# Graph-network kernel: output tail folded into the last diffusion step, hand-over between layers rescheduled, larger one-hot loop unroll

A Trainium2 kernel in raw Bass, reviewed for correctness before it was run.

## The reference

~~~python
import numpy as np
import jax
import jax.numpy as jnp
def _softmax(x, axis=-1):
    return jax.nn.softmax(x, axis=axis)
def _gelu(x):
    return jax.nn.gelu(x, approximate=True)
def _silu(x):
    return jax.nn.silu(x)
def _sigmoid(x):
    return jax.nn.sigmoid(x)
def _layernorm(x, axis=-1, eps=1e-05):
    m = jnp.mean(x, axis=axis, keepdims=True)
    v = jnp.var(x, axis=axis, keepdims=True)
    return (x - m) / jnp.sqrt(v + eps)
def _scatter_add(tgt, idx, src, axis=0):
    return tgt.at[idx].add(src)
def _segment_sum(src, seg, n):
    return jax.ops.segment_sum(src, seg, n)
kernel_name = 'mk_gnn_preln_d2_gnn_r32_c5fe02'
def setup_inputs(seed: int=0):
    np.random.seed(seed)
    _w = jnp.asarray
    def _rec_inputs():
        import jax
        import jax.numpy as jnp
        _gk = jax.random.key(seed)
        x = -0.0003713 + 1 * jax.random.normal(jax.random.fold_in(_gk, 1), (3125, 128), jnp.float32)
        src = jax.random.randint(jax.random.fold_in(_gk, 2), (50000,), 0, 3125, jnp.int32)
        dst = jnp.minimum((3125 * jax.random.uniform(jax.random.fold_in(_gk, 3), (50000,)) ** 2.0).astype(jnp.int32), 99999)
        _o = jnp.argsort(dst, stable=True)
        src = src[_o]
        dst = dst[_o]
        return (x, src, dst)
    x, src, dst = _rec_inputs()
    def _L0_gnn_setup():
        import jax, jax.numpy as jnp
        import numpy as np
        N_NODES = 3125
        N_EDGES = 20000
        IN_FEATS = 128
        OUT_FEATS = 128
        key = jax.random.key(seed)
        k1, k2, k3, k4, k5 = jax.random.split(key, 5)
        feature = jax.random.normal(k1, (N_NODES, IN_FEATS), dtype=jnp.float32)
        src = jax.random.randint(k2, (N_EDGES,), 0, N_NODES, dtype=jnp.int64)
        dst = jax.random.randint(k3, (N_EDGES,), 0, N_NODES, dtype=jnp.int64)
        bound = 1.0 / np.sqrt(IN_FEATS)
        W = jax.random.uniform(k4, (OUT_FEATS, IN_FEATS), minval=-bound, maxval=bound, dtype=jnp.float32)
        b = jax.random.uniform(k5, (OUT_FEATS,), minval=-bound, maxval=bound, dtype=jnp.float32)
        return {'feature': feature, 'src': src, 'dst': dst, 'W': W, 'b': b}
    _L0_gnn_all = _L0_gnn_setup()
    _L0_gnn_in = {k: v for k, v in _L0_gnn_all.items() if k in ('W', 'b')}
    del _L0_gnn_all
    def _L1_gnn_setup():
        import jax, jax.numpy as jnp
        import numpy as np
        N_NODES = 50000
        N_EDGES = 25000
        IN_DIM = 128
        HID = 128
        TIME = 6.0
        STEPS = 12
        key = jax.random.key(seed)
        ks = jax.random.split(key, 8)
        gat_out = jax.random.normal(ks[0], (N_NODES, IN_DIM), dtype=jnp.float32)
        edge_index = jax.random.randint(ks[1], (2, N_EDGES), 0, N_NODES, dtype=jnp.int64)
        W_in = jax.random.normal(ks[2], (IN_DIM, HID), dtype=jnp.float32) * (1.0 / np.sqrt(IN_DIM))
        b_in = jnp.zeros((HID,), dtype=jnp.float32)
        W1 = jax.random.normal(ks[3], (HID, 2 * HID), dtype=jnp.float32) * (1.0 / np.sqrt(HID))
        b1 = jnp.zeros((2 * HID,), dtype=jnp.float32)
        W2 = jax.random.normal(ks[4], (2 * HID, HID), dtype=jnp.float32) * (1.0 / np.sqrt(2 * HID))
        b2 = jnp.zeros((HID,), dtype=jnp.float32)
        clearance = jnp.full((1,), 0.1, dtype=jnp.float32)
        return {'gat_out': gat_out, 'edge_index': edge_index, 'W_in': W_in, 'b_in': b_in, 'W1': W1, 'b1': b1, 'W2': W2, 'b2': b2, 'clearance': clearance}
    _L1_gnn_all = _L1_gnn_setup()
    _L1_gnn_in = {k: v for k, v in _L1_gnn_all.items() if k in ('W_in', 'b_in', 'W1', 'b1', 'W2', 'b2', 'clearance')}
    del _L1_gnn_all
    return {'x': x, 'src': src, 'dst': dst, 'L0_gnn_W': _L0_gnn_in['W'], 'L0_gnn_b': _L0_gnn_in['b'], 'L1_gnn_W_in': _L1_gnn_in['W_in'], 'L1_gnn_b_in': _L1_gnn_in['b_in'], 'L1_gnn_W1': _L1_gnn_in['W1'], 'L1_gnn_b1': _L1_gnn_in['b1'], 'L1_gnn_W2': _L1_gnn_in['W2'], 'L1_gnn_b2': _L1_gnn_in['b2'], 'L1_gnn_clearance': _L1_gnn_in['clearance']}
def reference(x, src, dst, L0_gnn_W, L0_gnn_b, L1_gnn_W_in, L1_gnn_b_in, L1_gnn_W1, L1_gnn_b1, L1_gnn_W2, L1_gnn_b2, L1_gnn_clearance):
    import jax
    import jax.numpy as jnp
    def _L0_gnn_ref(feature, src, dst, W, b):
        import jax, jax.numpy as jnp
        import numpy as np
        N_NODES = 3125
        N_EDGES = 20000
        IN_FEATS = 128
        OUT_FEATS = 128
        msgs = feature[src]
        h = jax.ops.segment_sum(msgs, dst, num_segments=N_NODES)
        return h @ W.T + b
    def _L1_gnn_ref(gat_out, edge_index, W_in, b_in, W1, b1, W2, b2, clearance):
        import jax, jax.numpy as jnp
        import numpy as np
        N_NODES = 50000
        N_EDGES = 25000
        IN_DIM = 128
        HID = 128
        TIME = 6.0
        STEPS = 12
        N = gat_out.shape[0]
        dt = TIME / STEPS
        src, dst = (edge_index[0], edge_index[1])
        h = jnp.tanh(gat_out @ W_in + b_in)
        deg = jax.ops.segment_sum(jnp.ones((src.shape[0],), dtype=h.dtype), dst, num_segments=N)
        deg = jnp.clip(deg, 1.0, None)[:, None]
        decay = jax.nn.relu(clearance)
        def step(h, _):
            agg = jax.ops.segment_sum(h[src], dst, num_segments=N) / deg
            diff = jnp.tanh(jax.nn.gelu(agg @ W1 + b1, approximate=False) @ W2 + b2)
            h = h + (diff - decay * h) * dt
            return (h, None)
        h, _ = jax.lax.scan(step, h, None, length=STEPS)
        return h
    edge_index = jnp.stack([src, dst])
    h = jnp.maximum(_layernorm(x, axis=-1), 0.0)
    x = x + _L0_gnn_ref(h, src, dst, L0_gnn_W, L0_gnn_b)
    h = jnp.maximum(_layernorm(x, axis=-1), 0.0)
    x = x + _L1_gnn_ref(h, edge_index, L1_gnn_W_in, L1_gnn_b_in, L1_gnn_W1, L1_gnn_b1, L1_gnn_W2, L1_gnn_b2, L1_gnn_clearance)
    return x
_drawn_inputs = setup_inputs
def setup_inputs(seed=0):
    import zlib
    import numpy as np
    out = dict(_drawn_inputs(seed))
    spreads = {'L1_gnn_b_in': (0.0, 0.1), 'L1_gnn_b1': (0.0, 0.1), 'L1_gnn_b2': (0.0, 0.1)}
    factors = {'L0_gnn_b': 6.317}
    for name, (base, spread) in spreads.items():
        noise = np.random.default_rng([zlib.crc32(name.encode()), seed]).standard_normal(out[name].shape)
        drawn = base * np.exp(spread * noise) if base else spread * noise
        out[name] = jnp.asarray(drawn.astype(out[name].dtype))
    for name, factor in factors.items():
        out[name] = (out[name] * factor).astype(out[name].dtype)
    return out
~~~

## The kernel before

This version passed the check below.

Parts that the change does not touch are left out, as marked.

~~~python
from contextlib import ExitStack
import concourse.bass as bass
from concourse import mybir
ALU = mybir.AluOpType
ACT = mybir.ActivationFunctionType
AX = mybir.AxisListType
F32 = mybir.dt.float32
F16 = mybir.dt.float16
I32 = mybir.dt.int32
P = 128
STEPS = 12
DT = 6.0 / STEPS
EPS = 1e-5
LN_SCALE = 2.0 ** 11
J = 7
CAP = 3
CHAINS = 16
MARK = 2.0 ** 11
CH = 512
ds = bass.ds
def wait(eng, sem, value):
    if not (isinstance(value, int) and value <= 0):
# ... lines 23 to 34 left out
def graph_layers_kernel(nc, x, src, dst, W0, b0, W_in, b_in, W1, b1, W2, b2, clearance, out):
    N, D = x.shape
    E = src.shape[0]
    HID = W1.shape[1]
    KT = -(-N // P)
    LASTK = N - (KT - 1) * P
    NF = N // CH
    TAIL = N - NF * CH
    TPC = CH // P
    ROUNDS = -(-E // (P * CHAINS))
    EC = ROUNDS * CHAINS
    NPAD = N + N % 2
    WJ = -(-N // J)
    WJE = WJ + WJ % 2
    B = KT * J
    BS = B + B % 2
    SLOTS = B * CAP
    SETS = CHAINS // 4
    NCH = NF + 1
    PW = KT * 2 * D
    assert E % EC == 0 and D == P and HID == 2 * D and NF * TPC == KT - 1 and TAIL == LASTK
    rdeg_dram = nc.dram_tensor("rdeg_scratch", [WJ * J], F32, kind="Internal").ap()
    ln_dram = nc.dram_tensor("ln_scratch", [P, PW], F16, kind="Internal").ap()
    w_max_dram = nc.dram_tensor("w_max_scratch", [P * 3], F32, kind="Internal").ap()
    x1_dram = nc.dram_tensor("x1_scratch", [N, D], F32, kind="Internal").ap()
    def node_rows(dram, j):
        if isinstance(j, int) and j == NF:
            return dram[NF * CH:N, :]
        return dram[ds(j * CH, CH), :].rearrange("(a p) d -> p a d", p=P)
    with ExitStack() as ctx:
        def sb(name, shape, dt=F32):
            return ctx.enter_context(nc.sbuf_tensor(name, shape, dt))
        def sem(name):
            return ctx.enter_context(nc.semaphore(name))
# ... lines 69 to 86 left out
        decay = sb("decay", [P, 2])
        bound = sb("bound", [P, STEPS + 1])
        scale = sb("scale", [P, STEPS + 1])
        unscale = sb("unscale", [P, STEPS + 1])
        step_scale = sb("step_scale", [P, 2])
        gelu_scale = sb("gelu_scale", [P, STEPS])
        w_max = sb("w_max", [P, 9])
        mlp_unscale = sb("mlp_unscale", [P, 3])
        mlp_scale = sb("mlp_scale", [P, 3])
        out_unscale = sb("out_unscale", [P, 1])
        stat = sb("stat", [P, 8, TPC])
        overflow = sb("overflow", [P, 1], I32)
        def carver(region, dt, limit):
            at = [0]
            def carve(n, view=None):
                words = n if dt == F32 else n + n % 2
                start, at[0] = at[0], at[0] + words
                assert at[0] <= limit
                return region[:, start:start + n]
            return carve
        carve_f32 = carver(state, F32, KT * P)
        carve_f16 = carver(parts, F16, PW)
        def carve_f16_from_state(n):
            return carve_f32(-(-n // 2)).bitcast(F16)[:, 0:n]
        psum = ctx.enter_context(nc.psum_tensor("psum", [P, 8, CH], F32))
        ps = [psum[:, i, :] for i in range(8)]
# ... lines 113 to 122 left out
        def chain_tiles(i, r):
            if isinstance(r, int):
                return bucket_oh[:, 2 * i:2 * i + 2, r, 0:B]
            return bucket_oh[:, 2 * i:2 * i + 2, ds(r, 1), 0:B].rearrange("p q o b -> p q (o b)")
        x_all = adj[:, EC * BS:EC * BS + 2 * KT * D].bitcast(F32).rearrange("p (k d) -> p k d", k=KT)
        ln_sum, ln_neg_mean, ln_sq, ln_var, ln_root, ln_inv, ln_tmp = (
            adj[:, EC * BS + 2 * KT * (D + i):EC * BS + 2 * KT * (D + i + 1)].bitcast(F32) for i in range(7))
        one_column = carve_f16(2 * P)
        sum_in_row = [one_column[:, P - j:2 * P - j] for j in range(J)]
        all_ones, flag_f16 = carve_f16(P), carve_f16(1)
        ratio = mid
        rank_by_chain = rank.rearrange("p (q r) -> p q r", r=ROUNDS)
        hidden_f16 = hidden[:, :, :].rearrange("p a n -> p (a n)").bitcast(F16)
        scratch_f16, diff_f16, agg_f16 = (v[:, :].bitcast(F16) for v in (scratch, diff, agg))
        code_f16 = agg_f16[:, CH:CH + EC]
        RING = 4
        TURN = 4 * RING
        SLE = SLOTS + SLOTS % 2
        slot_oh = [hidden_f16[:, i * SLE:i * SLE + SLOTS] for i in range(3)] + [scratch_f16[:, 0:SLOTS]]
        ln_squares = hidden[:, 0, :].rearrange("p (b d) -> p b d", d=D)
        w1_f32 = hidden[:, 1, 0:HID]
        w2_f32 = hidden[:, 1, HID:2 * HID].rearrange("p (h d) -> p h d", h=2)
        w_max_all = scratch[:, 0:P * 3]
        row_low = [agg_f16[:, i * P:(i + 1) * P] for i in range(RING)]
        row_mid = [agg_f16[:, (RING + i) * P:(RING + i + 1) * P] for i in range(RING)]
        mid_oh = [hidden_f16[:, i * WJE:i * WJE + WJ] for i in range(4)] + [scratch_f16[:, i * WJE:i * WJE + WJ] for i in range(2)] + \
                 [diff_f16[:, 0:WJ]]
        src_oh = [agg_f16[:, i * P:(i + 1) * P] for i in range(J)]
        distance = [diff_f16[:, WJE + i * P:WJE + (i + 1) * P] for i in (0, 1, 2, 0, 1, 2, 3)]
        s_edges, s_w, s_fill, s_iota, s_id, s_const = (sem("s_edges"), sem("s_w"), sem("s_fill"), sem("s_iota"),
                                                       sem("s_id"), sem("s_const"))
        s_cd, s_w0t, s_codes = sem("s_cd"), sem("s_w0t"), sem("s_codes")
        s_tri, s_xall = sem("s_tri"), sem("s_xall")
        PROWS = E // EC
# ... lines 157 to 241 left out
        BY_DVE = (CHAINS - 4) * ROUNDS
        RTURN = 5
# ... lines 244 to 247 left out
        UNROLL = 10
        s_wm, s_wmout, s_wmall = sem("s_wm"), sem("s_wmout"), sem("s_wmall")
        with nc.Block() as block:
# ... lines 251 to 379 left out
            def _(act):
                act.wait_ge(s_xall, 32)
                for k in range(KT):
                    wait(act, s_ln0, k - TPC + 1)
                    nc.scalar.activation(ln_squares[:, k % TPC, :], x_all[:, k, :], ACT.Copy,
                                         accum_out=ln_sum[:, k:k + 1]).then_inc(s_ln0, 1)
# ... lines 386 to 391 left out
                for k in range(KT):
                    act.wait_ge(s_ln0, KT + 2 + k + (KT - TPC if k >= TPC else 0))
                    nc.scalar.activation(ln_squares[:, k % TPC, :], x_all[:, k, :], ACT.Square,
                                         accum_out=ln_sq[:, k:k + 1]).then_inc(s_ln0, 1)
# ... lines 396 to 425 left out
        CUT = [(0, SLOTS // 2), (SLOTS // 2, SLOTS)]
        with nc.Block() as block:
            @block.vector
            def _(dve):
                with dve.Fori(0, EC // TURN) as g:
                    for v in range(TURN):
# ... lines 432 to 435 left out
                        nc.vector.tensor_scalar(slot_oh[u], iota_slot, code[:, ds(c, 1)], None, ALU.is_equal)\
                            .then_inc(s_soh, 1)
                dve.wait_ge(s_sused, RING + EC)
                for h in range(2):
                    for i, (a, b) in enumerate(CUT):
                        nc.vector.tensor_copy(table[:, h, a:b], ps[2 * h + i][:, 0:b - a])
            @block.tensor
            def _(pe):
                pe.sem_inc(s_sused, RING)
                def products(g, first=False, final=False):
                    for v in range(TURN):
                        u = v % RING
                        pe.wait_ge(s_soh, g * TURN + v + 1)
                        for h, rows in ((0, row_low), (1, row_mid)):
                            if h == 1:
                                pe.wait_ge(s_smid, g * TURN + v + 1)
                            for i, (a, b) in enumerate(CUT):
                                last = nc.tensor.matmul(ps[2 * h + i][:, 0:b - a], rows[u], slot_oh[u][:, a:b],
# ... lines 454 to 471 left out
        KTURN = 5
        assert KT % KTURN == 0
        DEG = ps[J][:, 0:WJ]
        TPK = J * CAP
# ... lines 476 to 540 left out
        BPE = -(-N // CH)
# ... lines 542 to 545 left out
        with nc.Block() as block:
            @block.sync
            def _(sp):
                with overflowed(sp):
                    sp.dma_start(ln_dram[:, :], parts[:, PW:2 * PW]).then_inc(g_saved, 16)
                    sp.wait_ge(g_fill, 2)
                    for dram, tile in ((src, src_g), (dst, dst_g)):
# ... lines 553 to 555 left out
                    sp.wait_ge(g_saved, 16)
                    sp.dma_start(parts[:, PW:2 * PW], ln_dram[:, :]).then_inc(g_back, 16)
                    sp.wait_ge(g_back, 16)
            @block.gpsimd
# ... lines 560 to 572 left out
            def _(dve):
                with overflowed(dve):
# ... lines 575 to 578 left out
                    dve.wait_ge(g_edge_f, 2)
                    nc.vector.tensor_scalar(dst_f, dst_f, float(-(N // 2)), None, ALU.add).then_inc(g_edge_f, 1)
                    dve.wait_ge(g_edge_f, 3)
                    dve.sem_inc(s_evac, 1)
                    with dve.Fori(0, KT) as k:
# ... lines 584 to 590 left out
                        dve.wait_ge(s_oh, (k + 1) * EC)
                        nc.vector.tensor_scalar(src_f, src_f, float(-P), None, ALU.add).then_inc(s_rel, 1)
                        dve.wait_ge(s_rel, k + 1)
                        dve.wait_ge(s_ohused, 2 + (k + 1) * EC)
# ... lines 595 to 628 left out
        def layernorm(nc, link, sqrt_ready, root_ready, act_n, eng, xt, xc, sq, a, p):
# ... lines 630 to 636 left out
            link(nc.vector.tensor_reduce(sums, sq, AX.X, ALU.add))
            nc.vector.tensor_scalar(var, sums, 1.0 / D, EPS, ALU.mult, ALU.add).then_inc(sqrt_ready, 1)
            eng.wait_ge(sqrt_ready, act_n)
            eng.wait_ge(root_ready, act_n)
# ... lines 641 to 653 left out
        def parts4(t, j, h, a, p):
            v = parts[0:p, ds(parity(t) * PW + j * TPC * 2 * D, a * 2 * D)].rearrange("p (a h d) -> p a h d", a=a, h=2)
            return v[:, :, h, :]
        def tiled(t, a, p):
            return t[0:p, 0:a * D].rearrange("p (a d) -> p a d", a=a)
        x_buf = hidden[:, 0, :]
        xc_buf = hidden[:, 1, :]
        sq_buf = scratch
        def aggregate(eng, bank, t, j, wait_parts=None, between=None):
            w = width(j)
            for k in range(KT):
                if wait_parts is not None:
                    wait_parts(k)
                for h in range(2):
# ... lines 668 to 688 left out
        with nc.Block() as block:
            @block.sync
            def _(sp):
                for j in range(NCH):
                    a, p = (1, TAIL) if j == NF else (TPC, P)
                    wait(sp, s_x1, j)
                    sp.dma_start(tiled(x_buf, a, p) if j < NF else x_buf[0:p, 0:D], node_rows(x, j)).then_inc(s_xin1, 16)
                    sp.wait_ge(s_x1, j + 1)
                    sp.dma_start(node_rows(x1_dram, j), tiled(x1_buf, a, p) if j < NF else x1_buf[0:p, 0:D])\
# ... lines 698 to 708 left out
            def _(pool):
                pool.memset(parts[:, (KT - 1) * 2 * D:KT * 2 * D], 0.0).then_inc(s_pad, 1)
                pool.memset(state[:, N:KT * P], 0.0).then_inc(s_pad, 1)
            @block.tensor
            def _(pe):
                def product(j):
                    a, p = (1, TAIL) if j == NF else (TPC, P)
                    pe.wait_ge(s_sum, j + 1)
                    wait(pe, s_x1, j)
# ... lines 718 to 720 left out
                    last.then_inc(s_y, 1)
                def normed_to_features(j):
                    a, p = (1, TAIL) if j == NF else (TPC, P)
                    pe.wait_ge(s_ln, j + 1)
                    wait(pe, s_lntc, j)
# ... lines 726 to 728 left out
                    last.then_inc(s_lnt, 1)
                def input_product(j):
                    w = width(j)
                    pe.wait_ge(s_lntc, j + 1)
                    wait(pe, s_st, j)
                    nc.tensor.matmul(ps[4][:, 0:w], w_in[:, :], lnt_buf[:, 0:w], start=True, stop=True).then_inc(s_in, 1)
                def state_to_nodes(j):
                    a, p = (1, TAIL) if j == NF else (TPC, P)
                    pe.wait_ge(s_st, j + 1)
                    if j == NF:
                        pe.wait_ge(s_pad, 2)
                    wait(pe, s_lo, j)
                    for i in range(a):
                        last = nc.tensor.transpose(ps[5][:, i * D:(i + 1) * D],
                                                   state[:, j * CH + i * P:j * CH + (i + 1) * P], ident[:, :])
                    last.then_inc(s_stt, 1)
                for j in range(NCH):
                    def between(k, j=j):
                        if j >= 1 and k == 2:
                            product(j - 1)
                        if j >= 2 and k == 4:
                            normed_to_features(j - 2)
                        if j >= 2 and k == 9:
                            input_product(j - 2)
                        if j >= 2 and k == 16:
                            state_to_nodes(j - 2)
                    wait(pe, s_sum, j - 1)
                    aggregate(pe, sum_bank(j), 1, j, between=between).then_inc(s_g, 1)
                def wait_parts(k):
                    if k % TPC == 0:
                        pe.wait_ge(s_lo, k // TPC + 1)
                def last_chunks(k):
                    for at, part_of, j in ((1, normed_to_features, NF - 1), (2, product, NF), (6, input_product, NF - 1),
                                           (12, state_to_nodes, NF - 1), (19, normed_to_features, NF),
                                           (21, input_product, NF), (23, state_to_nodes, NF)):
                        if k == at:
                            part_of(j)
                aggregate(pe, ps[0], 0, 0, wait_parts, last_chunks).then_inc(t_agg, 1)
            @block.scalar
            def _(act):
                def root(j):
                    a, p = (1, TAIL) if j == NF else (TPC, P)
                    act.wait_ge(s_var1, j + 1)
                    nc.scalar.activation(stat[0:p, 3, 0:a], stat[0:p, 2, 0:a], ACT.Sqrt).then_inc(s_root1, 1)
                def features(j):
                    w = width(j)
                    act.wait_ge(s_lnt, j + 1)
                    wait(act, s_in, j)
                    nc.scalar.activation(lnt_buf[:, 0:w], ps[3][:, 0:w], ACT.Copy).then_inc(s_lntc, 1)
                def second_input(j):
                    w = width(j)
                    a, p = (1, TAIL) if j == NF else (TPC, P)
                    act.wait_ge(s_in, j + 1)
                    nc.scalar.activation(state[:, j * CH:j * CH + w], ps[4][:, 0:w], ACT.Tanh,
                                         bias=b_in_col[:, :]).then_inc(s_st, 1)
                    act.wait_ge(s_stt, j + 1)
                    if j == NF - 1:
                        act.wait_ge(s_rdegout, 16)
                    nc.scalar.activation(parts4(0, j, 0, a, p), tiled(ps[5], a, p), ACT.Copy,
                                         scale=scale[0:p, 0:1]).then_inc(s_hi, 1)
                for j in range(NCH):
# ... lines 790 to 797 left out
            def _(dve):
                link = Chain(dve, s_cf)
                def sums(j):
                    w = width(j)
                    dve.wait_ge(s_g, j + 1)
# ... lines 803 to 805 left out
                def normed(j):
                    a, p = (1, TAIL) if j == NF else (TPC, P)
                    dve.wait_ge(s_y, j + 1)
                    dve.wait_ge(s_xin1, 16 * (j + 1))
                    wait(dve, s_x1out, 16 * j)
                    link(nc.vector.tensor_tensor(tiled(x1_buf, a, p), tiled(ps[2], a, p), tiled(x_buf, a, p), ALU.add))
                    nc.vector.tensor_tensor(
                        tiled(x1_buf, a, p), tiled(x1_buf, a, p),
                        b0_row[0:p, :].rearrange("p (o d) -> p o d", o=1).broadcast_to([p, a, D]), ALU.add)\
                        .then_inc(s_x1, 1)
                    dve.wait_ge(s_x1, j + 1)
                    wait(dve, s_lnt, j)
                    layernorm(nc, link, s_var1, s_root1, j + 1, dve, tiled(x1_buf, a, p), tiled(xc_buf, a, p),
                              tiled(sq_buf, a, p), a, p)
                    nc.vector.tensor_scalar(tiled(xc_buf, a, p), tiled(xc_buf, a, p), 0.0, None, ALU.max)\
                        .then_inc(s_ln, 1)
                def low_halves(j):
                    a, p = (1, TAIL) if j == NF else (TPC, P)
                    dve.wait_ge(s_hi, j + 1)
                    nc.vector.scalar_tensor_tensor(parts4(0, j, 1, a, p), tiled(ps[5], a, p), scale[0:p, 0:1],
                                                   parts4(0, j, 0, a, p), ALU.mult, ALU.subtract).then_inc(s_lo, 1)
                nc.vector.tensor_scalar(rdeg_rows, DEG[0:J, :], 1.0, None, ALU.max).then_inc(s_degmax, 1)
                dve.wait_ge(s_degmax, 1)
                nc.vector.reciprocal(rdeg_rows, rdeg_rows).then_inc(s_rdeg, 1)
                sums(0)
                for j in range(NCH):
                    normed(j)
                    if j >= 1:
                        low_halves(j - 1)
                    if j < NF:
                        sums(j + 1)
                low_halves(NF)
        (t_aggs, t_ahi, t_alo, t_hid, t_gelu, t_hhi, t_hlo, t_out, t_tanh, t_cs, t_state, t_shi, t_slo, t_tr,
         t_parts, t_rdeg, t_x1, t_fin, t_store, t_scale, t_pad) = (
            sem("t_aggs"), sem("t_ahi"), sem("t_alo"), sem("t_hid"), sem("t_gelu"), sem("t_hhi"),
            sem("t_hlo"), sem("t_out"), sem("t_tanh"), sem("t_cs"), sem("t_state"), sem("t_shi"), sem("t_slo"),
            sem("t_tr"), sem("t_parts"), sem("t_rdeg"), sem("t_x1"), sem("t_fin"), sem("t_store"), sem("t_scale"),
            sem("t_pad"))
        OUTB, TRB = ps[5], ps[6]
        LAST = STEPS - 1
        hidden_lo = hidden[:, 1, :].bitcast(F16)
        state_f16 = hidden[:, 0, :].bitcast(F16)
        TE = TAIL + TAIL % 2
        small_f16 = room[:, 4 * TAIL:4 * P].bitcast(F16)
        full = Buffers(
            agg=agg[:, :],
            agg_half=[scratch_f16[:, h * CH:(h + 1) * CH] for h in range(2)],
            hid=[hidden[:, 0, :], diff[:, :]],
            hid_half=[[agg_f16[:, i * CH:(i + 1) * CH], hidden_lo[:, i * CH:(i + 1) * CH]] for i in range(2)],
            diff=diff[:, :],
            state_half=[state_f16[:, h * CH:(h + 1) * CH] for h in range(2)],
            hid_banks=[ps[3], ps[4]])
        tail = Buffers(
            agg=room[:, 0:TAIL],
            agg_half=[small_f16[:, i * TE:i * TE + TAIL] for i in range(2)],
            hid=[room[:, i * TAIL:(i + 1) * TAIL] for i in (1, 2)],
            hid_half=[[small_f16[:, (2 + 2 * i + h) * TE:(2 + 2 * i + h) * TE + TAIL] for h in range(2)]
                      for i in range(2)],
            diff=room[:, 3 * TAIL:4 * TAIL],
            state_half=[small_f16[:, 6 * TE + h * P:6 * TE + (h + 1) * P] for h in range(2)],
            hid_banks=[ps[7][:, 0:TAIL], ps[7][:, P:P + TAIL]])
        def bufs(j):
            return tail if j == NF else full
        def agg_bank(j):
            return ps[2] if j == NF else ps[j % 2]
        def shape_of(j):
            return (1, TAIL) if j == NF else (TPC, P)
        def state_cols(j, i=0, n=None):
            return state[:, ds(j * CH + i * P, width(j) if n is None else n)]
        HALVES = ((0, 0), (1, 0), (0, 1))
        with nc.Block() as block:
            @block.sync
            def _(sp):
                def step(t):
                    for j in range(NF):
                        if j >= 1:
                            sp.wait_ge(t_aggs, t * NCH + j)
                        elif not isinstance(t, int):
                            sp.wait_ge(t_aggs, t * NCH - 1)
                        sp.dma_start(rdeg[:, :], rdeg_of(j)).then_inc(t_rdeg, 16)
                step(0)
                with sp.Fori(1, STEPS) as t:
                    step(t)
                for j in range(NCH):
                    a, p = shape_of(j)
                    if j == 0:
                        sp.wait_ge(t_gelu, 2 * STEPS * NCH)
                    else:
                        sp.wait_ge(t_fin, j)
                    sp.dma_start(tiled(scratch, a, p) if j < NF else scratch[0:p, 0:D], node_rows(x1_dram, j)).then_inc(t_x1, 16)
                    sp.wait_ge(t_fin, j + 1)
                    sp.dma_start(node_rows(out, j), tiled(rdeg, a, p) if j < NF else rdeg[0:p, 0:D]).then_inc(t_store, 16)
                sp.wait_ge(t_store, 16 * NCH)
            @block.gpsimd
            def _(pool):
                for h in range(2):
                    pool.memset(tail.state_half[h], 0.0).then_inc(t_pad, 1)
            @block.tensor
            def _(pe):
                def chunk_sum(t, j, wait_parts=None, between=None):
                    n = t * NCH + j
                    if not (isinstance(n, int) and n < 2):
                        wait(pe, t_aggs, n - 1)
                    aggregate(pe, agg_bank(j), t, j, wait_parts, between).then_inc(t_agg, 1)
                def project_up(t, j):
                    n = t * NCH + j
                    w = width(j)
                    wait(pe, t_alo, n + 1)
                    wait(pe, t_gelu, 2 * (n - NF) if j == NF else 2 * n)
                    for half in range(2):
                        for i, (hw, ha) in enumerate(HALVES):
# ... lines 917 to 920 left out
                def project_down(t, j):
# ... lines 922 to 924 left out
                    for half in range(2):
                        wait(pe, t_hlo, 2 * n + 1 + half)
                        for i, (hw, ha) in enumerate(HALVES):
                            last = nc.tensor.matmul(OUTB[:, 0:w], w2_half[hw][:, half, :],
                                                    bufs(j).hid_half[half][ha][:, 0:w],
                                                    start=(half == 0 and i == 0), stop=(half == 1 and i == 2))
                    last.then_inc(t_out, 1)
                def to_nodes(t, j):
                    n = t * NCH + j
                    wait(pe, t_slo, n + 1)
                    if j == NF and isinstance(t, int):
                        pe.wait_ge(t_pad, 2)
                    wait(pe, t_parts, n)
                    for i in range(shape_of(j)[0]):
                        for h in range(2):
                            last = nc.tensor.transpose(TRB.bitcast(F16)[:, (2 * i + h) * D:(2 * i + h + 1) * D],
                                                       bufs(j).state_half[h][:, i * P:(i + 1) * P], ident_f16[:, :])
                    last.then_inc(t_tr, 1)
                def to_nodes_last(j):
                    n = LAST * NCH + j
                    wait(pe, t_state, n + 1)
                    if j >= 1:
                        wait(pe, t_fin, j)
                    else:
                        wait(pe, t_parts, LAST * NCH)
                    for i in range(shape_of(j)[0]):
                        last = nc.tensor.transpose(TRB[:, i * D:(i + 1) * D], state_cols(j, i, P), ident[:, :])
                    last.then_inc(t_tr, 1)
                def middle(t, final=False):
                    for j in range(1, NCH):
                        def between(k, j=j):
                            if k == MID[0]:
                                project_up(t, j - 1)
                            if k == MID[1]:
                                project_down(t, j - 1)
                            if k == MID[2] and not final:
                                to_nodes(t, j - 1)
                        chunk_sum(t, j, between=between if j < NF else None)
                def bridge(t):
                    def wait_parts(k):
                        if k == 0:
                            wait(pe, t_parts, t * NCH + NF - 1)
                        if k == (NF - 1) * TPC:
                            wait(pe, t_parts, t * NCH + NF)
                        if k == NF * TPC:
                            wait(pe, t_parts, (t + 1) * NCH)
                    def between(k):
                        for at, part_of, j in zip(BRIDGE, (project_up, project_up, project_down, project_down,
                                                           to_nodes, to_nodes), (NF - 1, NF) * 3):
                            if k == at:
                                part_of(t, j)
                    chunk_sum(t + 1, 0, wait_parts, between)
                MID = (5, 12, 21)
                BRIDGE = (0, 3, 8, 12, 16, 19)
                middle(0)
                bridge(0)
                with pe.Fori(0, (LAST - 1) // 2) as pair:
                    for t in (pair * 2 + 1, pair * 2 + 2):
                        middle(t)
                        bridge(t)
                middle(LAST, True)
                for part_of in (project_up, project_down):
                    for j in (NF - 1, NF):
                        part_of(LAST, j)
                for j in range(NCH):
                    to_nodes_last(j)
            @block.scalar
            def _(act):
                def gelu(t, j):
                    n = t * NCH + j
                    w = width(j)
                    if j < NF:
                        wait(act, t_tr, min(n, LAST * NCH) if isinstance(t, int) else n)
                        wait(act, t_state, n)
                    for half in range(2):
                        wait(act, t_hid, 2 * n + 2 if j == NF else 2 * n + 1 + half)
                        nc.scalar.activation(bufs(j).hid[half][:, 0:w], bufs(j).hid_banks[half][:, 0:w], ACT.Gelu,
                                             bias=b1_col[:, half:half + 1], scale=step_scale[:, 0:1]).then_inc(t_gelu, 1)
                def tanh(t, j):
                    n = t * NCH + j
# ... lines 1005 to 1008 left out
                def split_nodes(t, j):
                    n = t * NCH + j
                    a, p = shape_of(j)
                    wait(act, t_tr, n + 1)
                    nc.scalar.activation(parts[0:p, ds(parity(t + 1) * PW + j * TPC * 2 * D, a * 2 * D)],
                                         TRB.bitcast(F16)[0:p, 0:a * 2 * D], ACT.Copy).then_inc(t_parts, 1)
                def step(t, final=False):
                    for j in range(NF - 1):
                        gelu(t, j)
                        tanh(t, j)
                        if not final:
                            split_nodes(t, j)
                    for part_of in (gelu, tanh, split_nodes)[:2 if final else 3]:
                        for j in (NF - 1, NF):
                            part_of(t, j)
                step(0)
                with act.Fori(0, (LAST - 1) // 2) as pair:
                    step(pair * 2 + 1)
                    step(pair * 2 + 2)
                step(LAST, True)
            @block.vector
            def _(dve):
                def mean(t, j):
                    n = t * NCH + j
                    w = width(j)
                    b = bufs(j)
                    r = rdeg_tail if j == NF else rdeg
                    wait(dve, t_agg, n + 1)
                    if j < NF:
                        wait(dve, t_rdeg, 16 * (t * NF + j + 1))
                    wait(dve, t_out, n - NF if j == NF else n)
                    nc.vector.tensor_tensor(b.agg[:, 0:w], agg_bank(j)[:, 0:w], r[:, 0:w], ALU.mult).then_inc(t_aggs, 1)
                    wait(dve, t_aggs, n + 1)
# ... lines 1042 to 1045 left out
                def split_hidden(t, j):
# ... lines 1047 to 1049 left out
                    for half in range(2):
                        wait(dve, t_gelu, 2 * n + 1 + half)
                        nc.vector.tensor_scalar(b.hid_half[half][0][:, 0:w], b.hid[half][:, 0:w], mlp_scale[:, 1:2],
                                                None, ALU.mult).then_inc(t_hhi, 1)
                        wait(dve, t_hhi, 2 * n + 1 + half)
                        nc.vector.scalar_tensor_tensor(b.hid_half[half][1][:, 0:w], b.hid[half][:, 0:w],
                                                       mlp_scale[:, 1:2], b.hid_half[half][0][:, 0:w],
                                                       ALU.mult, ALU.subtract).then_inc(t_hlo, 1)
                def update(t, j, final):
                    n = t * NCH + j
                    w = width(j)
                    b = bufs(j)
                    wait(dve, t_tanh, n + 1)
                    nc.vector.scalar_tensor_tensor(b.diff[:, 0:w], state_cols(j), decay[:, 1:2], b.diff[:, 0:w],
                                                   ALU.mult, ALU.add).then_inc(t_cs, 1)
                    wait(dve, t_cs, n + 1)
                    nc.vector.scalar_tensor_tensor(state_cols(j), b.diff[:, 0:w], DT, state_cols(j),
                                                   ALU.mult, ALU.add).then_inc(t_state, 1)
                    if not final:
                        wait(dve, t_state, n + 1)
                        if j == NF and isinstance(t, int):
                            dve.wait_ge(t_pad, 2)
                        nc.vector.tensor_scalar(b.state_half[0][:, 0:w], state_cols(j), step_scale[:, 1:2], None,
                                                ALU.mult).then_inc(t_shi, 1)
                        wait(dve, t_shi, n + 1)
                        nc.vector.scalar_tensor_tensor(b.state_half[1][:, 0:w], state_cols(j), step_scale[:, 1:2],
                                                       b.state_half[0][:, 0:w], ALU.mult, ALU.subtract)\
                            .then_inc(t_slo, 1)
                def finish(j):
                    a, p = shape_of(j)
                    wait(dve, t_tr, LAST * NCH + j + 1)
                    wait(dve, t_x1, 16 * (j + 1))
                    if j >= 1:
                        wait(dve, t_store, 16 * j)
                    nc.vector.tensor_tensor(tiled(rdeg, a, p), tiled(scratch, a, p), tiled(TRB, a, p), ALU.add)\
                        .then_inc(t_fin, 1)
                def step(t, final=False):
                    wait(dve, t_gelu, t * 2 * NCH)
                    wait(dve, t_slo, t * NCH)
                    nc.vector.tensor_copy(step_scale[:, 0:1], gelu_scale[:, ds(t, 1)])
                    nc.vector.tensor_copy(step_scale[:, 1:2], scale[:, ds(t + 1, 1)]).then_inc(t_scale, 1)
                    wait(dve, t_scale, t + 1)
                    mean(t, 0)
                    for j in range(1, NF):
                        split_hidden(t, j - 1)
                        update(t, j - 1, final)
                        mean(t, j)
                    mean(t, NF)
                    for j in (NF - 1, NF):
                        split_hidden(t, j)
                    for j in (NF - 1, NF):
                        update(t, j, final)
                step(0)
                with dve.Fori(0, (LAST - 1) // 2) as pair:
                    step(pair * 2 + 1)
                    step(pair * 2 + 2)
                step(LAST, True)
                for j in range(NCH):
                    finish(j)
_INS = ['x', 'src', 'dst', 'L0_gnn_W', 'L0_gnn_b', 'L1_gnn_W_in', 'L1_gnn_b_in', 'L1_gnn_W1', 'L1_gnn_b1', 'L1_gnn_W2',
        'L1_gnn_b2', 'L1_gnn_clearance']
def kernel(**inputs):
    import numpy as _np
    import concourse.bacc as _bacc
    from concourse import mybir as _mybir
    from concourse.bass_utils import run_bass_kernel_spmd as _run
    nc = _bacc.Bacc("TRN2", target_bir_lowering=False, num_devices=1)
    arrays, args = {}, []
    for name in _INS:
        a = _np.ascontiguousarray(inputs[name])
        arrays[f"in_{name}"] = a
        args.append(nc.dram_tensor(f"in_{name}", a.shape, _mybir.dt.from_np(a.dtype), kind="ExternalInput").ap())
    shape = inputs['x'].shape
    args.append(nc.dram_tensor("out_0", shape, _mybir.dt.float32, kind="ExternalOutput").ap())
    graph_layers_kernel(nc, *args)
    r = _run(nc, [arrays], core_ids=[0])
    return r.results[0]["out_0"]
~~~

## The change

The change shortens the ends of phases where engines wait on each other. The layer-1 output, x1 plus the final state, is now finished chunk by chunk during the last step: all of x1 is prefetched into the half of `parts` that the last step does not read, the sum is made in place, and each chunk is stored while later chunks still compute. In the layer before, the last transposes and the last chunk's sums are moved so that aggregation is not held back. The bridge slots between steps are shifted, and the one-hot loop unrolls 40 columns per trip instead of 16.

~~~diff
--- before.py
+++ after.py
@@ -135,9 +135,9 @@
         hidden_f16 = hidden[:, :, :].rearrange("p a n -> p (a n)").bitcast(F16)
         scratch_f16, diff_f16, agg_f16 = (v[:, :].bitcast(F16) for v in (scratch, diff, agg))
         code_f16 = agg_f16[:, CH:CH + EC]
         RING = 4
-        TURN = 4 * RING
+        TURN = 10 * RING
         SLE = SLOTS + SLOTS % 2
         slot_oh = [hidden_f16[:, i * SLE:i * SLE + SLOTS] for i in range(3)] + [scratch_f16[:, 0:SLOTS]]
         ln_squares = hidden[:, 0, :].rearrange("p (b d) -> p b d", d=D)
         w1_f32 = hidden[:, 1, 0:HID]
@@ -749,18 +749,19 @@
                         if j >= 2 and k == 4:
                             normed_to_features(j - 2)
                         if j >= 2 and k == 9:
                             input_product(j - 2)
-                        if j >= 2 and k == 16:
+                        if j >= 2 and k == 16 and j < NF:
                             state_to_nodes(j - 2)
                     wait(pe, s_sum, j - 1)
                     aggregate(pe, sum_bank(j), 1, j, between=between).then_inc(s_g, 1)
                 def wait_parts(k):
                     if k % TPC == 0:
                         pe.wait_ge(s_lo, k // TPC + 1)
                 def last_chunks(k):
-                    for at, part_of, j in ((1, normed_to_features, NF - 1), (2, product, NF), (6, input_product, NF - 1),
-                                           (12, state_to_nodes, NF - 1), (19, normed_to_features, NF),
+                    for at, part_of, j in ((8, state_to_nodes, NF - 2), (10, normed_to_features, NF - 1),
+                                           (11, product, NF), (12, input_product, NF - 1),
+                                           (18, state_to_nodes, NF - 1), (20, normed_to_features, NF),
                                            (21, input_product, NF), (23, state_to_nodes, NF)):
                         if k == at:
                             part_of(j)
                 aggregate(pe, ps[0], 0, 0, wait_parts, last_chunks).then_inc(t_agg, 1)
@@ -829,11 +830,13 @@
                 nc.vector.reciprocal(rdeg_rows, rdeg_rows).then_inc(s_rdeg, 1)
                 sums(0)
                 for j in range(NCH):
                     normed(j)
+                    if j == NF - 1:
+                        sums(NF)
                     if j >= 1:
                         low_halves(j - 1)
-                    if j < NF:
+                    if j < NF - 1:
                         sums(j + 1)
                 low_halves(NF)
         (t_aggs, t_ahi, t_alo, t_hid, t_gelu, t_hhi, t_hlo, t_out, t_tanh, t_cs, t_state, t_shi, t_slo, t_tr,
          t_parts, t_rdeg, t_x1, t_fin, t_store, t_scale, t_pad) = (
@@ -871,31 +874,43 @@
         def shape_of(j):
             return (1, TAIL) if j == NF else (TPC, P)
         def state_cols(j, i=0, n=None):
             return state[:, ds(j * CH + i * P, width(j) if n is None else n)]
+        x1_all = parts[:, 0:PW].bitcast(F32).rearrange("p (k d) -> p k d", k=KT)
+        def x1_of(j):
+            a, p = shape_of(j)
+            return x1_all[0:p, j * TPC:j * TPC + a, :]
         HALVES = ((0, 0), (1, 0), (0, 1))
         with nc.Block() as block:
             @block.sync
             def _(sp):
-                def step(t):
-                    for j in range(NF):
+                def load_rdeg(t, j):
                         if j >= 1:
                             sp.wait_ge(t_aggs, t * NCH + j)
                         elif not isinstance(t, int):
                             sp.wait_ge(t_aggs, t * NCH - 1)
                         sp.dma_start(rdeg[:, :], rdeg_of(j)).then_inc(t_rdeg, 16)
+                def step(t):
+                    for j in range(NF):
+                        load_rdeg(t, j)
                 step(0)
-                with sp.Fori(1, STEPS) as t:
+                with sp.Fori(1, LAST) as t:
                     step(t)
-                for j in range(NCH):
+                sp.wait_ge(t_agg, LAST * NCH)
+                sp.dma_start(x1_all[:, 0:KT - 1, :], x1_dram[0:NF * CH, :].rearrange("(k p) d -> p k d", p=P))\
+                    .then_inc(t_x1, 16)
+                sp.dma_start(x1_all[0:TAIL, KT - 1, :], x1_dram[NF * CH:N, :]).then_inc(t_x1, 16)
+                def store(j):
                     a, p = shape_of(j)
-                    if j == 0:
-                        sp.wait_ge(t_gelu, 2 * STEPS * NCH)
-                    else:
-                        sp.wait_ge(t_fin, j)
-                    sp.dma_start(tiled(scratch, a, p) if j < NF else scratch[0:p, 0:D], node_rows(x1_dram, j)).then_inc(t_x1, 16)
                     sp.wait_ge(t_fin, j + 1)
-                    sp.dma_start(node_rows(out, j), tiled(rdeg, a, p) if j < NF else rdeg[0:p, 0:D]).then_inc(t_store, 16)
+                    sp.dma_start(node_rows(out, j), x1_of(j) if j < NF else x1_all[0:TAIL, KT - 1, :])\
+                        .then_inc(t_store, 16)
+                for j in range(NF):
+                    load_rdeg(LAST, j)
+                    if j >= 2:
+                        store(j - 2)
+                for j in range(NF - 2, NCH):
+                    store(j)
                 sp.wait_ge(t_store, 16 * NCH)
             @block.gpsimd
             def _(pool):
                 for h in range(2):
@@ -956,10 +971,13 @@
                             if k == MID[0]:
                                 project_up(t, j - 1)
                             if k == MID[1]:
                                 project_down(t, j - 1)
-                            if k == MID[2] and not final:
-                                to_nodes(t, j - 1)
+                            if k == MID[2]:
+                                if final:
+                                    to_nodes_last(j - 1)
+                                else:
+                                    to_nodes(t, j - 1)
                         chunk_sum(t, j, between=between if j < NF else None)
                 def bridge(t):
                     def wait_parts(k):
                         if k == 0:
@@ -974,9 +992,9 @@
                             if k == at:
                                 part_of(t, j)
                     chunk_sum(t + 1, 0, wait_parts, between)
                 MID = (5, 12, 21)
-                BRIDGE = (0, 3, 8, 12, 16, 19)
+                BRIDGE = (2, 4, 9, 13, 18, 20)
                 middle(0)
                 bridge(0)
                 with pe.Fori(0, (LAST - 1) // 2) as pair:
                     for t in (pair * 2 + 1, pair * 2 + 2):
@@ -985,9 +1003,9 @@
                 middle(LAST, True)
                 for part_of in (project_up, project_down):
                     for j in (NF - 1, NF):
                         part_of(LAST, j)
-                for j in range(NCH):
+                for j in (NF - 1, NF):
                     to_nodes_last(j)
             @block.scalar
             def _(act):
                 def gelu(t, j):
@@ -1077,13 +1095,10 @@
                             .then_inc(t_slo, 1)
                 def finish(j):
                     a, p = shape_of(j)
                     wait(dve, t_tr, LAST * NCH + j + 1)
-                    wait(dve, t_x1, 16 * (j + 1))
-                    if j >= 1:
-                        wait(dve, t_store, 16 * j)
-                    nc.vector.tensor_tensor(tiled(rdeg, a, p), tiled(scratch, a, p), tiled(TRB, a, p), ALU.add)\
-                        .then_inc(t_fin, 1)
+                    wait(dve, t_x1, 32)
+                    nc.vector.tensor_tensor(x1_of(j), x1_of(j), tiled(TRB, a, p), ALU.add).then_inc(t_fin, 1)
                 def step(t, final=False):
                     wait(dve, t_gelu, t * 2 * NCH)
                     wait(dve, t_slo, t * NCH)
                     nc.vector.tensor_copy(step_scale[:, 0:1], gelu_scale[:, ds(t, 1)])
@@ -1093,8 +1108,10 @@
                     for j in range(1, NF):
                         split_hidden(t, j - 1)
                         update(t, j - 1, final)
                         mean(t, j)
+                        if final:
+                            finish(j - 1)
                     mean(t, NF)
                     for j in (NF - 1, NF):
                         split_hidden(t, j)
                     for j in (NF - 1, NF):
@@ -1103,9 +1120,9 @@
                 with dve.Fori(0, (LAST - 1) // 2) as pair:
                     step(pair * 2 + 1)
                     step(pair * 2 + 2)
                 step(LAST, True)
-                for j in range(NCH):
+                for j in (NF - 1, NF):
                     finish(j)
 _INS = ['x', 'src', 'dst', 'L0_gnn_W', 'L0_gnn_b', 'L1_gnn_W_in', 'L1_gnn_b_in', 'L1_gnn_W1', 'L1_gnn_b1', 'L1_gnn_W2',
         'L1_gnn_b2', 'L1_gnn_clearance']
 def kernel(**inputs):
~~~

## The check

The check is the build for the chip, then a run in the instruction-level simulator with its race detector on. The run must end, and the outputs must be finite and agree with the reference within bounds. The ways it can end:

A. it passes
B. a data race: two accesses to the same memory (SBUF, PSUM or DRAM) that nothing orders, a PSUM bank conflict among them
C. a semaphore race: a wait that different increments can meet, or an increment or clear that is not ordered with a wait and can change what the wait sees
D. deadlock or hang: instructions wait on each other for ever, whether the build finds the cycle, the simulator stops, or the run times out
E. NaN or inf turns up in an output or on the way
F. wrong values: finite, but they differ from the reference by more than the check allows
G. a read of memory that was never written or still holds another tile's data, or an access out of bounds
H. the build refuses the kernel: no space, an operand or instruction that the hardware rules do not allow, or a check of the builder such as low-precision accumulation
I. the chip stops the program with an error

## The review, before the run

Constants: N=3125, KT=25, NF=6, NCH=7, TAIL=53, EC=400, LAST=11.

**One-hot loop.** `TURN = 10 * RING` is 40, and 400/40 = 10 whole trips. 40 is a multiple of `RING`, so `u = v % RING` continues across trips. Safe as far as the visible lines show.

**Layer hand-over.** `state_to_nodes(4)` moves to k=8 of the last aggregate. It needs `s_st` 5 and `s_lo` 4, both produced without it. The `s_lo` 5 wait falls at k=16, the `s_lo` 6 wait at k=20 (after transpose 5 at k=18), and the `s_lo` 7 wait at k=24 (after transpose 6 at k=23). DVE now runs `sums(NF)` before `low_halves(4)`. Transpose 4 now follows aggregate 6. `sums` still runs once per chunk. No cycle found.

**Bridge.** `to_nodes` for chunk 5 at k=18 precedes the k=20 wait, and chunk 6 at k=20 precedes the k=24 wait. Safe.

**x1 prefetch.** `x1_all` is parity 0 of `parts`, 6400 fp16 = 3200 fp32 = 25·128. The last step reads parity 1. `sp.wait_ge(t_agg, LAST * NCH)` is 77, so every aggregate through (10,6), the last parity-0 read, has completed. The two loads give 32, which `finish` awaits. Shapes [128,24,128] and [53,128] match. Safe.

**Last step.** `finish(j-1)` follows `mean(j)`, whose aggregate contains `to_nodes_last(j-1)`. The next transpose into TRB waits for `t_fin`. Stores wait for `t_fin`, cover chunks 0–6, and are drained by the 112 wait. The capped `t_tr` wait of 77 in `gelu` suffices, since the last step writes no state halves. Safe.

**rdeg, least trusted.** There is one `rdeg` buffer, refilled by SP for each full chunk and read by DVE in `mean`. For chunk 0 the guard is:

`elif not isinstance(t, int): sp.wait_ge(t_aggs, t * NCH - 1)`

Formerly steps 1–11 all came from `Fori`, so `t` was symbolic and the wait existed. The new `Fori(1, LAST)` stops at 10, and step 11 calls `load_rdeg(LAST, j)` with a Python integer. For j=0 neither branch fires, so the wait for `t_aggs` 76 disappears. That wait showed that `mean(10,5)`, n=75, had finished with `rdeg`.

The new `t_agg` 77 wait does not replace it. Aggregate (10,6) has n=76 and runs after `wait(pe, t_aggs, n - 1)`, which is 75. That proves only `mean(10,4)`. Its bank is ps[2], so it need not wait for chunk 5's mean. PE's other waits before that increment (`t_alo`, `t_hlo` and `t_slo` for chunk 4) also concern DVE work before `mean(10,5)`. SP's previous `rdeg` load waited for `t_aggs` 75 as well, and the x1 loads between are not awaited.

So the DMA `sp.dma_start(rdeg[:, :], rdeg_of(0))` for step 11 is unordered with the `tensor_tensor` of `mean(10,5)` that reads `r[:, 0:w]`. It is also unordered with completion of the previous `rdeg` DMA, whose only awaiter is that same mean. The Trainium skill's DMA page says that DMAs on one queue are not ordered by it.

In time the read probably finishes while the 50 narrow matmuls of aggregate (10,6) run, so the values would likely be right. The detector needs an ordering and there is none. The same hole lets two loads in flight share `t_rdeg` around the wait for 16·66, a possible semaphore complaint. The data write lands before its increment, so the data race should come first.

Numerics: the same fp32 add with the same operands. No new uninitialised read.

A 0.09, B 0.73, C 0.10, D 0.03, E 0.01, F 0.02, G 0.01, H 0.01, I 0.00

Forecast: B.

## The result

The version failed with a data race.

~~~text
RaceCondition: Single-core race (core 0)
WRITE(rdeg) without proper synchronization with prior op READ(rdeg) which is DVE instruction #2845, but this WRITE is only synchronized with DVE instructions through #2844. The current op is SDMA packets on HWDGE queue of SP (qSPDynamicHW) engines 0,1,2,3,4,5,6,7,8,9,10,11,12,13,14,15 (#98 on engine 0).
Prior Instruction I-11577 : DVE TensorTensor wait:S[t_out]>=R[DVE_tmp_11532] out=[dt.float32@agg_set:[[512, 128], [1, 512]]] in=[dt.float32@psum_set+512:[[4096, 128], [1, 512]], dt.float32@rdeg_set:[[512, 128], [1, 512]]] op=AluOpType.mult  update:S[t_aggs]++1
Current Instruction I-8276 :  SP DMACopy out=[dt.float32@rdeg_set:[[512, 128], [1, 512]]] in=[dt.float32@rdeg_scratch_set:[[0, 128], [1, 512]]] queue=qSPDynamicHW mode=Copy oob_is_err=True cce_op=AluOpType.bypass single_packet=False ant_dge_precooked=True  update:S[t_rdeg]+=16
~~~

## The repair

A later version passed the same check. Against the failing version:

~~~diff
--- before.py
+++ after.py
@@ -880,19 +880,19 @@
             a, p = shape_of(j)
             return x1_all[0:p, j * TPC:j * TPC + a, :]
         HALVES = ((0, 0), (1, 0), (0, 1))
         with nc.Block() as block:
             @block.sync
             def _(sp):
                 def load_rdeg(t, j):
                         if j >= 1:
                             sp.wait_ge(t_aggs, t * NCH + j)
-                        elif not isinstance(t, int):
+                        elif not (isinstance(t, int) and t == 0):
                             sp.wait_ge(t_aggs, t * NCH - 1)
                         sp.dma_start(rdeg[:, :], rdeg_of(j)).then_inc(t_rdeg, 16)
                 def step(t):
                     for j in range(NF):
                         load_rdeg(t, j)
                 step(0)
                 with sp.Fori(1, LAST) as t:
                     step(t)
                 sp.wait_ge(t_agg, LAST * NCH)
~~~

## Why

The fault lies in a type test that the change made wrong. `load_rdeg` guards the first chunk of a step with:

`elif not isinstance(t, int):`
`sp.wait_ge(t_aggs, t * NCH - 1)`

The test stood for "not step 0", because nothing comes before the first load in that block. It held while SP ran `step(0)` and then `sp.Fori(1, STEPS)`: every later step had a symbolic `t`. The change shortens the loop to `sp.Fori(1, LAST)` and issues the last step's loads with `load_rdeg(LAST, j)`. `LAST` is the Python integer 11, so for j = 0 neither branch fires and SP issues the load with no wait on `t_aggs`.

The lost wait is for 11·7 − 1 = 76. `mean(t, j)` raises `t_aggs` to t·7 + j + 1, so 76 means that `mean(10, 5)` has finished. That is the last reader of `rdeg` in step 10, since chunk 6 uses `rdeg_tail`.

What SP still waits for is `sp.wait_ge(t_agg, LAST * NCH)`, that is 77, the end of aggregate (10, 6).

- Before that aggregate PE waits for `t_aggs` 75, which covers `mean(10, 4)`.
- During aggregate (10, 5) it runs `to_nodes(10, 4)`, which waits for `t_slo` 75, the last instruction of `update(10, 4)`.
- In DVE's code order `mean(10, 5)` comes directly after that update.

So the proof reaches the instruction before the read and stops.

The message fits. The write is synchronized "through #2844" and the read is #2845.

- The reader is a `TensorTensor` with `op=AluOpType.mult` on `psum_set+512`, which is bank 1, the bank of odd full chunks. Its wait value is in a register, and step 10 is the second step of the last trip of DVE's pair loop.
- The writer is the SP copy into `rdeg_set` from `rdeg_scratch_set` with no offset shown, as chunk 0 would have. `rdeg_of` is left out, so this last point is a fit and not a proof.

The x1 loads in between do not help, because SP does not wait for them and DVE does not touch them before `finish`.

The repair changes one line, to `elif not (isinstance(t, int) and t == 0):`. Symbolic steps wait as before, step 0 still skips, and step 11 now waits for `t_aggs` 76, which the reader itself raises on completion. That is a true order of the overwrite after the read, so it cures the fault and does not merely silence the check. It adds no cycle: what `mean(10, 5)` needs from SP is the load of chunk 5, which SP issued earlier. It also closes the second hole, two `rdeg` loads in flight on `t_rdeg`, because that mean waits for the earlier load at 16·66.

Everything else in the change stayed as it was in the version that passed: `TURN`, the moved transposes and sums, `BRIDGE`, the x1 prefetch into `parts`, the early `finish` and the stores. None of it had to change for the check to pass.

The evidence does not settle whether the values would have come out wrong. The message calls the read the prior operation, so in the simulated order the read came first. Whether the detector would also have objected to `t_rdeg` is not shown.

## On a chip

It could do harm: if DVE were late, the chunk-0 reciprocals of step 11 would overwrite `rdeg` under the multiply of chunk 5 in step 10, giving wrong means with no error. The timing makes that unlikely, since aggregate (10, 6) and the issue of two x1 loads lie before the write, but nothing enforces it. This rests on the code and on the Trainium skill's page "Trainium Architecture — The Big Picture", which says engines are ordered only by semaphores and calls unsynchronized access to the same memory a real hazard; no run on a chip is shown.

## The review in hindsight

The review was right in letter and place. The deciding step was to ask what type `t` has at the new call: "step 11 calls `load_rdeg(LAST, j)` with a Python integer. For j=0 neither branch fires". It then did not accept the new `t_agg` 77 wait as a substitute, but followed PE's waits back to DVE and found that they end at chunk 4. The tool's pair, #2844 proven and #2845 not, fits that boundary.

Two small points. The review also listed the previous `rdeg` load as unordered with the new one; the tool named only the read. And "The data write lands before its increment, so the data race should come first" is a thin reason for ranking B over C. It says how one DMA finishes, not in which order a detector tests data and semaphores.

## What to carry to other kernels

When a trip is peeled off a `Fori` loop, its index can turn from symbolic to a plain integer, so re-evaluate every `isinstance(t, int)` test for the peeled value. A guard meant for the first trip should name that trip, as `isinstance(t, int) and t == 0` does. When one wait goes and another appears, follow the new one back to the very instruction that last reads the buffer: here a later PE count proved DVE only up to the instruction before the read. Likely timing is no order; before a DMA refills a single-buffered tile that another engine's compute instructions read, check that a wait or a barrier proves every such earlier read complete, most plainly a wait on the last reader's own increment.
